# A change to a kernel

A Trainium2 kernel in raw Bass. Each change is traced through the code before it is run; then its result is given, and at the end why.

## The inputs

From the reference program:

~~~python
kernel_name = 'mk_prb_d1_jaxref_r8_b42707'
_drawn_inputs = setup_inputs
def setup_inputs(seed: int=0):
    np.random.seed(seed)
    _w = jnp.asarray
    def _L0_attn_setup():
        import jax, jax.numpy as jnp
        import numpy as np
        B, T, D, R = (4, 256, 128, 32)
        key = jax.random.key(seed)
        kx, ku = jax.random.split(key)
        x = jax.random.normal(kx, (B, T, D), dtype=jnp.float32)
        U = jax.random.normal(ku, (D, R), dtype=jnp.float32) * 0.05
        return {'x': x, 'U': U}
    _L0_attn_in = _L0_attn_setup()
    def _L0_ffn_setup():
        import jax, jax.numpy as jnp
        import numpy as np
        B, S, H = (4, 256, 128)
        E, K = (8, 2)
        I_R, I_S = (4 * H, 8 * H)
        CAP_FACTOR = 1.25
        SCALE = 1.0
        key = jax.random.key(seed)
        ks = jax.random.split(key, 9)
        std = 0.02
        return {'x': jax.random.normal(ks[0], (B, S, H), jnp.float32), 'router_w': std * jax.random.normal(ks[1], (E, H), jnp.float32), 'rg': std * jax.random.normal(ks[2], (E, H, I_R), jnp.float32), 'ru': std * jax.random.normal(ks[3], (E, H, I_R), jnp.float32), 'rd': std * jax.random.normal(ks[4], (E, I_R, H), jnp.float32), 'sg': std * jax.random.normal(ks[5], (H, I_S), jnp.float32), 'su': std * jax.random.normal(ks[6], (H, I_S), jnp.float32), 'sd': std * jax.random.normal(ks[7], (I_S, H), jnp.float32)}
    _L0_ffn_in = _L0_ffn_setup()
    _d = {'L0_attn_x': _L0_attn_in['x'], 'L0_attn_U': _L0_attn_in['U'], 'L0_ffn_router_w': _L0_ffn_in['router_w'], 'L0_ffn_rg': _L0_ffn_in['rg'], 'L0_ffn_ru': _L0_ffn_in['ru'], 'L0_ffn_rd': _L0_ffn_in['rd'], 'L0_ffn_sg': _L0_ffn_in['sg'], 'L0_ffn_su': _L0_ffn_in['su'], 'L0_ffn_sd': _L0_ffn_in['sd']}
    _x0 = _d['L0_attn_x']
    _d['L0_attn_x'] = jax.random.normal(jax.random.fold_in(jax.random.key(seed), 1), (4, 512, 128), dtype=_x0.dtype)
    del _x0
    return _d
def setup_inputs(seed=0):
    import zlib
    import numpy as np
    out = dict(_drawn_inputs(seed))
    spreads = {}
    factors = {'L0_attn_U': 8.0,
     'L0_ffn_router_w': 8.0,
     'L0_ffn_rg': 8.0,
     'L0_ffn_ru': 8.0,
     'L0_ffn_rd': 8.0,
     'L0_ffn_sg': 6.802,
     'L0_ffn_su': 6.762,
     'L0_ffn_sd': 6.765}
    for name, (base, spread) in spreads.items():
        noise = np.random.default_rng([zlib.crc32(name.encode()), seed]).standard_normal(out[name].shape)
        drawn = base * np.exp(spread * noise) if base else spread * noise
        out[name] = jnp.asarray(drawn.astype(out[name].dtype))
    for name, factor in factors.items():
        out[name] = (out[name] * factor).astype(out[name].dtype)
    return out
~~~

## The kernel

This version passes the check below. Parts that the changes do not touch are left out, as marked.

~~~python
from contextlib import ExitStack
import concourse.bass as bass
from concourse import mybir
ALU = mybir.AluOpType
ACT = mybir.ActivationFunctionType
AX_X = mybir.AxisListType.X
F32 = mybir.dt.float32
F32R = mybir.dt.float32r
BF16 = mybir.dt.bfloat16
I32 = mybir.dt.int32
P = 128
LN_EPS = 1e-5
RMS_EPS = 1.1920928955078125e-07
CAP_FACTOR = 1.25
TOP_K = 2
def moe_attention_kernel(nc, x_in, U_in, rw_in, rg_in, ru_in, rd_in, sg_in, su_in, sd_in, out):
    B, S, D = x_in.shape
    R = U_in.shape[1]
    E, _, IR = rg_in.shape
    IS = sg_in.shape[1]
    assert D == P and S == 512 and R == 32 and TOP_K == 2
    T = B * S
    NT = T // P
    TG = S // P
    CAP = max(int(CAP_FACTOR * T / E), 1)
    CR = IR // P
    CS = IS // P
    NO_SLOT = E * CAP
    TAIL = CAP - 2 * P
    assert 0 < TAIL <= P and E <= 8
    PASSES = [(0,), (1, 2, 3)]
    pass_of = [i for i, gs in enumerate(PASSES) for _ in gs]
    assert len(pass_of) == B
    WARMING = 60
    EARLY = B - 1
    RW = D + 2
    XB = 5
    ON_DVE = [2, 3, 2, 2]
    ON_POOL = [1, 0, 1, 1]
    by_pool = [sum(ON_POOL[:g + 1]) for g in range(B)]
    WIDE = range(1, EARLY)
    NR = slice(3 * R, 3 * R + 4 * B)
    SPREAD = ()
    ORDER = [("block", b, c) for b in range(EARLY) for c in range(CS)]
    for e in range(E):
        ORDER += [("expert", e, c) for c in range(CR)]
        if e in SPREAD:
            ORDER.append(("block", B - 1, SPREAD.index(e)))
    ORDER += [("block", B - 1, c) for c in range(len(SPREAD), CS)]
    at = {chunk: q for q, chunk in enumerate(ORDER)}
    FIRST = at["block", WIDE[0], 0]
    SPLIT = [q for q, (kind, i, _) in enumerate(ORDER) if kind == "expert" or i in WIDE]
    nth_split = {q: w for w, q in enumerate(SPLIT)}
    PARTS = 4
    LAG = 3
    JOBS = [("block", b) for b in WIDE] + [("expert", e) for e in range(E)]
    END = at["expert", E - 1, CR - 1]
    CLOSE = END + 2
    def down_step(q):
        return CLOSE if q == END else min(q + LAG, END + 1)
    def chunks_down(step):
        return [q for q in SPLIT if q != END and down_step(q) == step]
    def closing_chunk(job):
        kind, i = job
        return at[kind, i, (CS if kind == "block" else CR) - 1]
    def job_after(step):
        for n, job in enumerate(JOBS[:-1]):
            if down_step(closing_chunk(job)) + 1 == step:
                return n
        return None
    def width(q):
        return S if ORDER[q][0] == "block" else CAP
    DVE_WEIGHTS = 5
    DVE_DOWN_WEIGHTS = 4
    EW = 5
    RD = 4
    slots_dram = nc.dram_tensor("slots_dram", (E * CAP, RW), F32).ap()
    routed_dram = nc.dram_tensor("routed_dram", (2 * T, D), F32).ap()
# ... lines 79 to 81 left out
    with ExitStack() as ctx:
        def sb(name, shape, dt=F32):
            return ctx.enter_context(nc.sbuf_tensor(name, shape, dt))
        def sem(name):
            return ctx.enter_context(nc.semaphore(name))
# ... lines 87 to 133 left out
        std = sb("std", [P, NT])
        rms = sb("rms", [P, NT])
        z = sb("z", [P, NT, E])
        z2 = sb("z2", [P, NT, E])
# ... lines 138 to 154 left out
        sw_raw = sb("sw_raw", [P, 2, IS])
        sw_hi = sb("sw_hi", [P, 2, IS], F32R)
        sw_lo = sb("sw_lo", [P, 2, IS], F32R)
        sd = sb("sd", [P, CS, D])
        assert IS == 2 * IR
        ew_raw = sw_raw[:, :, :].rearrange("p s (m i) -> p s m i", m=2)
        ew_hi = sb("ew_hi", [P, 3, 2, IR], F32R)
        ew_lo = sb("ew_lo", [P, 3, 2, IR], F32R)
        def weights_of(e):
            s = e % EW
            if s < 3:
                return ew_hi[:, s, :, :], ew_lo[:, s, :, :]
            return ew_more[:, s - 3, 0, :, :], ew_more[:, s - 3, 1, :, :]
        rd_raw = sb("rd_raw", [P, 2, CR, D])
        def down_weights_of(e):
            s = e % RD
            if s < 2:
                return rd_hi[:, s, :, :], rd_lo[:, s, :, :]
            return rd_more[:, s - 2, 0, :, :], rd_more[:, s - 2, 1, :, :]
        xg = sb("xg", [P, XB, 3, RW])
        xgT_hi = sb("xgT_hi", [P, 2, CAP], F32R)
        xgT_lo = sb("xgT_lo", [P, 2, CAP], F32R)
        silu = sb("silu", [P, 2, S])
        hid_s = sb("hid_s", [P, CS, S])
        hid_hi = sb("hid_hi", [P, PARTS, S], F32R)
        hid_lo = sb("hid_lo", [P, PARTS, S], F32R)
        assert CS == 2 * TG and B % 2 == 0
        assert CS * D + 2 * CR * D <= T
        sd_hi, sd_lo = [t[:, 0:CS * D].rearrange("p (c d) -> p c d", c=CS) for t in (yL, yR)]
        rd_hi, rd_lo = [t[:, CS * D:CS * D + 2 * CR * D].rearrange("p (s c d) -> p s c d", s=2, c=CR)
                        for t in (yL, yR)]
        turned_out = sb("turned_out", [P, S])
        eo = sb("eo", [P, 2, 3, D])
        with ExitStack() as room:
            probs = room.enter_context(nc.sbuf_tensor("probs", [P, 2, TG, S], F32))
            ysq = room.enter_context(nc.sbuf_tensor("ysq", [P, S], F32))
            norm_parts = room.enter_context(nc.sbuf_tensor("norm_parts", [P, S], F32R))
            lgT = room.enter_context(nc.sbuf_tensor("lgT", [P, S], F32))
        with ExitStack() as room:
            ew_more = room.enter_context(nc.sbuf_tensor("ew_more", [P, 2, 2, 2, IR], F32R))
            rd_more = room.enter_context(nc.sbuf_tensor("rd_more", [P, 2, 2, CR, D], F32R))
        with ExitStack() as room:
            routed = room.enter_context(nc.sbuf_tensor("routed", [P, 2, NT, D], F32))
        bank = [ctx.enter_context(nc.psum_tensor(f"bank{i}", [P, 512], F32)) for i in range(8)]
        gate_b = [bank[0], bank[2]]
        up_ring = [bank[1], bank[3], bank[4]]
        down_b = [bank[4], bank[5]]
        sums_b = bank[5]
        turn_b = [bank[6], bank[7]]
        tokens_b = [bank[6], bank[0], bank[3], bank[0]]
        y_b = [bank[4], bank[6], bank[5], bank[7]]
        assert B * R == P
        norm_b = bank[6]
        first_down_b = down_b[1]
        LR = slice(3 * R, 3 * R + E)
        FIRST_BANKS = [(0, 1), (2, 3), (4, 5), (6, 7), (1, 2), (1, 2), (3, 5), (1, 2)]
        assert len(FIRST_BANKS) == FIRST
        y_kept = turned_out
        BEGUN = 7
        AHEAD = 4
        def y_source(g):
            return y_kept if g == 2 else y_b[g]
        def gate_bank(q):
            return bank[FIRST_BANKS[q][0]] if q < FIRST else gate_b[(q - FIRST) % 2]
        def up_bank(q):
            return bank[FIRST_BANKS[q][1]] if q < FIRST else up_ring[(q - FIRST) % 3]
        rw_ps = bank[7][:, 2 * P:2 * P + E]
        assert 4 * E == P // B
        lg_ps = bank[0][:, :].rearrange("p (j g i) -> p j g i", j=TG, g=B)[:, :, :, 0:E]
        rank_cols = slice(NT * 2 * E, NT * 3 * E)
        rank_ps = bank[0][:, rank_cols].rearrange("p (e t) -> p e t", e=E)
        tot_ps = bank[0][:, NT * 3 * E:NT * 4 * E]
        x_in_s = [sem(f"x_loaded{g}") for g in range(B)]
        x_second_half = sem("x_second_half")
        rw_loaded, U_loaded = sem("rw_loaded"), sem("U_loaded")
        sw_loaded = [sem(f"sw_loaded{h}") for h in range(CS // 2)]
        sd_loaded = sem("sd_loaded")
        ew_loaded = [sem(f"ew_loaded{i}") for i in range(2)]
        rd_loaded = [sem(f"rd_loaded{i}") for i in range(2)]
        xg_loaded = [sem(f"xg_loaded{i}") for i in range(XB)]
        xg_padded = sem("xg_padded")
        slots_emptied = sem("slots_emptied")
        scattered = sem("scattered")
        eo_written = [sem(f"eo_written{i}") for i in range(2)]
        routed_loaded = [[sem(f"routed_loaded{k}{g}") for g in range(B)] for k in range(2)]
        row2_copied = sem("row2_copied")
        routed_zeroed = sem("routed_zeroed")
        out_written = sem("out_written")
        pool_step = sem("pool_step")
        ids_set, ident_set, consts = sem("ids_set"), sem("ident_set"), sem("consts")
        fill_set, fill_zeroed = sem("fill_set"), sem("fill_zeroed")
        ones_set, slot0_set = sem("ones_set"), sem("slot0_set")
        dve_step = sem("dve_step")
        ve_ready = sem("ve_ready")
        root_ready = sem("root_ready")
        rstd_ready, nmr_ready = sem("rstd_ready"), sem("nmr_ready")
        xn_ready = sem("xn_ready")
        xn_ready_act, xn_ready_pool = sem("xn_ready_act"), sem("xn_ready_pool")
        lgT_zeroed = sem("lgT_zeroed")
        rw_turned, rw_hi_s, rw_ready = sem("rw_turned"), sem("rw_hi_s"), sem("rw_ready")
        U_hi_s, U_ready = sem("U_hi_s"), sem("U_ready")
        xnT_turned, xnT_hi_s, xnT_ready = sem("xnT_turned"), sem("xnT_hi_s"), sem("xnT_ready")
        lgT_copied, lg_done = sem("lgT_copied"), sem("lg_done")
        y_kept_s = sem("y_kept_s")
        second_ready, later_ready, ends_ready = sem("second_ready"), sem("later_ready"), sem("ends_ready")
        y_done, y_hi_s, y_ready = sem("y_done"), sem("y_hi_s"), sem("y_ready")
        ysq_ready, n_done, nhi_ready = sem("ysq_ready"), sem("n_done"), sem("nhi_ready")
        norm_split, yL_ready = sem("norm_split"), sem("yL_ready")
        y_lo_s, first_yR = sem("y_lo_s"), sem("first_yR")
        rms_ready = sem("rms_ready")
        m2_ready, e2_asked, e2_ready = sem("m2_ready"), sem("e2_asked"), sem("e2_ready")
        sel_ready, rank_done = sem("sel_ready"), sem("rank_done")
        pos_ready = sem("pos_ready")
        slots_ready = sem("slots_ready")
        score_done, prob_ready = sem("score_done"), sem("prob_ready")
        att_done, att_added = sem("att_done"), sem("att_added")
        sw_hi_s, sw_ready, sw_ready_dve = sem("sw_hi_s"), sem("sw_ready"), sem("sw_ready_dve")
        ew_hi_s, ew_split_dve, ew_split_pool = sem("ew_hi_s"), sem("ew_split_dve"), sem("ew_split_pool")
        rd_hi_s, rd_split_dve, rd_split_pool = sem("rd_hi_s"), sem("rd_split_dve"), sem("rd_split_pool")
        xg_turned, xg_hi_s, xg_ready = sem("xg_turned"), sem("xg_hi_s"), sem("xg_ready")
        gate_done, chunk_done = sem("gate_done"), sem("chunk_done")
        silu_ready, hid_ready = sem("silu_ready"), sem("hid_ready")
        first_down, end_down, turned = sem("first_down"), sem("end_down"), sem("turned")
        sd_hi_s, sd_split = sem("sd_hi_s"), sem("sd_split")
        hid_hi_s, hid_split, parts_used = sem("hid_hi_s"), sem("hid_split"), sem("parts_used")
        out_copied = sem("out_copied")
        block_added, eo_ready = sem("block_added"), sem("eo_ready")
        summed = sem("summed")
        def wait_expert_weights(engine, e):
            if e < DVE_WEIGHTS:
                engine.wait_ge(ew_split_dve, 2 * (e + 1))
            else:
                engine.wait_ge(ew_split_pool, e - DVE_WEIGHTS + 1)
        def wait_expert_down_weights(engine, e):
            if e < DVE_DOWN_WEIGHTS:
                engine.wait_ge(rd_split_dve, e + 1)
            else:
                engine.wait_ge(rd_split_pool, e - DVE_DOWN_WEIGHTS + 1)
        block = ctx.enter_context(nc.Block())
        @block.sync
        def _(sp):
            def load_expert_weights(e, s):
                sp.dma_start(ew_raw[:, s, 0, :], rg_in[e]).then_inc(ew_loaded[s], 16)
                sp.dma_start(ew_raw[:, s, 1, :], ru_in[e]).then_inc(ew_loaded[s], 16)
            def load_down(e, s):
                sp.dma_start(rd_raw[:, s, :, :], rd_in[e].rearrange("(c p) d -> p c d", p=P)
                             ).then_inc(rd_loaded[s], 16)
            def load_slots(e):
                s = e % XB
                rows = slots_dram[e * CAP:(e + 1) * CAP, :]
                sp.dma_start(xg[:, e % XB, 0:2, :], rows[0:2 * P, :].rearrange("(p r) d -> p r d", r=2)
                             ).then_inc(xg_loaded[s], 16)
                sp.dma_start(xg[0:TAIL, e % XB, 2, :], rows[2 * P:CAP, :]).then_inc(xg_loaded[s], 16)
            def load_x(g):
                sp.dma_start(acc[:, TG * g:TG * g + TG, :], x_v[g]).then_inc(x_in_s[g], 16)
            def load_shared(h, first, last):
                cols = slice(2 * P * first, 2 * P * last)
                sp.dma_start(sw_raw[:, 0, cols], sg_in[:, cols]).then_inc(sw_loaded[h], 16)
                sp.dma_start(sw_raw[:, 1, cols], su_in[:, cols]).then_inc(sw_loaded[h], 16)
            for i, loaded in ((0, x_in_s[0]), (2, x_second_half)):
                sp.dma_start(acc[:, i:i + 2, :], x_v[0][:, i:i + 2, :]).then_inc(loaded, 16)
            load_x(1)
            load_shared(0, 0, 1)
            for g in range(2, B):
                load_x(g)
# ... lines 320 to 326 left out
            sp.dma_start(slots_dram.rearrange("(p a) d -> p a d", p=P),
                         fill[:, :].rearrange("p (o d) -> p o d", o=1).to_broadcast([P, E * CAP // P, RW])
                         ).then_inc(slots_emptied, 16)
            sp.dma_start(sd[:, :, :], sd_in.rearrange("(c p) d -> p c d", p=P)).then_inc(sd_loaded, 16)
# ... lines 331 to 333 left out
            sp.dma_start(row2[:, :, 2:RW], xn).then_inc(row2_copied, 16)
            sp.wait_ge(sw_ready, CS // 2 - 1)
            sp.wait_ge(sw_ready_dve, 1)
            for e in range(2):
                load_expert_weights(e, e)
                load_down(e, e)
            sp.dma_start(routed_dram.rearrange("(p a) d -> p a d", p=P),
                         fill[:, 2:RW].rearrange("p (o d) -> p o d", o=1).to_broadcast([P, 2 * T // P, D])
                         ).then_inc(routed_zeroed, 16)
            def next_expert_weights(e):
                wait_expert_weights(sp, e - 2)
                load_expert_weights(e, e % 2)
            def next_down(e):
                wait_expert_down_weights(sp, e - 2)
                load_down(e, e % 2)
            def next_slots(e):
                before = e - XB
                sp.wait_ge(eo_written[before % 2], 48 * (before // 2 + 1))
                load_slots(e)
            def load_routed(k):
                for g in range(B):
                    sp.dma_start(routed[:, k, TG * g:TG * g + TG, :].rearrange("p t d -> p (t d)"), routed_v[k, g]
                                 ).then_inc(routed_loaded[k][g], 16)
# ... lines 357 to 388 left out
        def _(pool):
            steps = [0]
            def after(ins):
                steps[0] += 1
                ins.then_inc(pool_step, 1)
                pool.wait_ge(pool_step, steps[0])
            G = nc.gpsimd
# ... lines 396 to 412 left out
            after(G.tensor_tensor(minus_lo[:, :], lo_pairs[:, 0:1], lo_pairs[:, 1:2], ALU.add))
            G.tensor_scalar(minus_lo[:, :], minus_lo[:, :], -1.0, None, ALU.mult)
            G.affine_select(out=seg[:, :].rearrange("p (e t) -> p e t", e=E),
                            in_=ones_f[:, 0:E * NT].rearrange("p (e t) -> p e t", e=E),
# ... lines 417 to 422 left out
            def split_shared(i):
                cols = slice(2 * P * i, 2 * P * (i + 1))
                pool.wait_ge(sw_hi_s, i + 1)
                G.tensor_tensor(sw_lo[:, :, cols], sw_raw[:, :, cols], sw_hi[:, :, cols].bitcast(F32),
                                ALU.subtract).then_inc(sw_ready, 1)
            def normalize(g):
                t = TG * g + ON_DVE[g]
                pool.wait_ge(rstd_ready, pass_of[g] + 1)
                G.tensor_scalar(xn[:, t, :], acc[:, t, :], mv[:, t, 0:1], rstd[:, 0, t:t + 1],
                                ALU.subtract, ALU.mult).then_inc(xn_ready_pool, 1)
            normalize(0)
            split_shared(0)
# ... lines 435 to 442 left out
            normalize(3)
            after(G.tensor_tensor(std[:, :], ve[:, 0, :], rstd[:, 0, :], ALU.mult))
            G.tensor_tensor(rms[:, :], std[:, :], rstd[:, 1, :], ALU.mult).then_inc(rms_ready, 1)
            split_shared(3)
            def route_places():
                pool.wait_ge(later_ready, 1)
                after(G.tensor_scalar(later_i[:, :], later[:, :], float(T), None, ALU.mult))
                G.tensor_tensor(row1[:, :, 1].bitcast(I32), place_i[:, 0, :], later_i[:, :], ALU.add)
                after(G.tensor_tensor(row2[:, :, 1].bitcast(I32), place_i[:, 1, :], later_i[:, :], ALU.subtract))
            def route_gap():
                pool.wait_ge(m2_ready, 1)
                after(G.tensor_tensor(gap[:, :], m2[:, :], m1[:, :], ALU.subtract))
                G.tensor_scalar(gap[:, :], gap[:, :], -87.5, None, ALU.max).then_inc(e2_asked, 1)
            def route_weights():
                pool.wait_ge(e2_ready, 1)
                after(G.tensor_scalar(row1[:, :, 0], th[:, :], -0.5, 0.5, ALU.mult, ALU.add))
                after(G.tensor_tensor(row2[:, :, 0], row1[:, :, 0], e2[:, :], ALU.mult))
            route_gap()
            pool.wait_ge(second_ready, 1)
            G.tensor_scalar(ends[:, :, :], experts[:, :, :], float(CAP), float(CAP), ALU.mult, ALU.add
                            ).then_inc(ends_ready, 1)
            route_places()
# ... lines 465 to 476 left out
            def split_weights(e):
                pool.wait_ge(ew_hi_s, 2 * (e + 1))
                hi, lo = weights_of(e)
                G.tensor_tensor(lo, ew_raw[:, e % 2, :, :], hi.bitcast(F32), ALU.subtract).then_inc(ew_split_pool, 1)
            def split_down_weights(e):
                pool.wait_ge(rd_hi_s, e + 1)
                hi, lo = down_weights_of(e)
                G.tensor_tensor(lo, rd_raw[:, e % 2, :, :], hi.bitcast(F32), ALU.subtract).then_inc(rd_split_pool, 1)
            def write_routed(e):
                pool.wait_ge(eo_ready, e + 1)
                for r in range(3):
                    n = P if r < 2 else TAIL
                    G.indirect_dma_start(
                        routed_dram, bass.IndirectOffsetOnAxis(xg[0:n, e % XB, r, 1:2].bitcast(I32), 0),
                        eo[0:n, e % 2, r, :], None,
                        bounds_check=2 * T - 1, oob_is_err=False).then_inc(eo_written[e % 2], 16)
# ... lines 493 to 500 left out
        def _(act):
            C = nc.scalar
            def root_of(gs):
                ts = slice(TG * gs[0], TG * (gs[-1] + 1))
                act.wait_ge(ve_ready, pass_of[gs[0]] + 1)
                C.activation(root[:, :, ts], ve[:, :, ts], ACT.Sqrt, scale=0.25).then_inc(root_ready, 1)
            def normalize(g):
                act.wait_ge(nmr_ready, pass_of[g] + 1)
                for t in range(TG * g + ON_DVE[g] + ON_POOL[g], TG * g + TG):
                    last = C.activation(xn[:, t, :], acc[:, t, :], ACT.Identity, bias=nmr[:, t:t + 1],
                                        scale=rstd[:, 0, t:t + 1])
                last.then_inc(xn_ready_act, 1)
            def turned_hi(g):
                act.wait_ge(xnT_turned, g + 1)
                C.copy(xnT_hi[:, S * g:S * g + S], tokens_b[g][:, :]).then_inc(xnT_hi_s, 1)
            def y_hi(g):
                cols = slice(S * g, S * g + S)
                C.copy(yL[0:3 * R, cols], y_source(g)[0:3 * R, :])
                C.copy(yR[0:3 * R, cols], y_source(g)[0:3 * R, :]).then_inc(y_hi_s, 1)
            def keep_y():
                act.wait_ge(y_done, 3)
                C.copy(y_kept[0:3 * R, :], y_b[2][0:3 * R, :]).then_inc(y_kept_s, 1)
            def square_y(g):
                own, copy = slice(R * g, R * g + R), slice(R * min(g, 2), R * min(g, 2) + R)
                if g == 2:
                    act.wait_ge(y_kept_s, 1)
                else:
                    act.wait_ge(y_done, g + 1)
                C.activation(ysq[own, :], y_source(g)[copy, :], ACT.Square).then_inc(ysq_ready, 1)
            def copy_logits(g):
                act.wait_ge(y_done, g + 1)
                C.copy(lgT[R * g:R * g + E, :], y_b[g][LR, :]).then_inc(lgT_copied, 1)
            def n_hi():
                act.wait_ge(n_done, 1)
                C.copy(norm_parts[NR, :], norm_b[NR, :]).then_inc(nhi_ready, 1)
            def n_left(g):
                act.wait_ge(norm_split, 1)
                C.activation(yL[NR, S * g:S * g + S], norm_parts[NR, :].bitcast(F32), ACT.Identity,
                             bias=first_two[g][NR, :], scale=last_two[g][NR, :]).then_inc(yL_ready, 1)
            def first_n_right():
                C.activation(yR[NR, 0:S], norm_parts[NR, :].bitcast(F32), ACT.Identity,
                             bias=last_two[0][NR, :], scale=first_two[0][NR, :]).then_inc(first_yR, 1)
            def exps(b, js=range(TG)):
                for j in js:
                    t = TG * b + j
                    act.wait_ge(score_done, t + 1)
                    if j == 0 and b >= 2:
                        act.wait_ge(att_done, 2 * (b - 1))
                    C.activation(probs[:, b % 2, j, :], bank[j][:, :], ACT.Exp, scale=2.0
                                 ).then_inc(prob_ready, 1)
            def silu_chunk(q):
                act.wait_ge(gate_done, q + 1)
                if q >= 2:
                    act.wait_ge(hid_ready, q - 1)
                n = width(q)
                C.activation(silu[:, q % 2, 0:n], gate_bank(q)[:, 0:n], ACT.Silu).then_inc(silu_ready, 1)
            def split_hi(q):
                w, n = nth_split[q], width(q)
                act.wait_ge(hid_ready, q + 1)
                if w >= PARTS:
                    act.wait_ge(parts_used, w - PARTS + 1)
                C.copy(hid_hi[:, w % PARTS, 0:n], up_bank(q)[:, 0:n]).then_inc(hid_hi_s, 1)
            def copy_out(job):
                q = closing_chunk(JOBS[job])
                act.wait_ge(parts_used, nth_split[q] + 1)
                act.wait_ge(turned, job)
                C.copy(turned_out[:, 0:width(q)], sums_b[:, 0:width(q)]).then_inc(out_copied, 1)
            def round_weights(e, w):
                if w == 0:
                    act.wait_ge(ew_loaded[e % 2], 32 * (e // 2 + 1))
                    if e >= EW:
                        act.wait_ge(chunk_done, at["expert", e - EW, CR - 1] + 1)
                    elif e >= 3:
                        act.wait_ge(att_done, 2 * B)
                C.copy(weights_of(e)[0][:, w, :], ew_raw[:, e % 2, w, :]).then_inc(ew_hi_s, 1)
            def round_down_weights(e):
                act.wait_ge(rd_loaded[e % 2], 16 * (e // 2 + 1))
                if e >= RD:
                    act.wait_ge(parts_used, nth_split[at["expert", e - RD, CR - 1]] + 1)
                elif e >= 2:
                    act.wait_ge(y_ready, B - 1)
                    act.wait_ge(lg_done, 1)
                C.copy(down_weights_of(e)[0], rd_raw[:, e % 2, :, :]).then_inc(rd_hi_s, 1)
            def slots_hi(e):
                act.wait_ge(xg_turned, e + 1)
                if e >= 2:
                    act.wait_ge(chunk_done, at["expert", e - 2, CR - 1] + 1)
                C.copy(xgT_hi[:, e % 2, :], turn_b[0][:, 0:CAP]).then_inc(xg_hi_s, 1)
            def round_shared(i):
                cols = slice(2 * P * i, 2 * P * (i + 1))
                act.wait_ge(sw_loaded[i], 32)
                C.copy(sw_hi[:, :, cols], sw_raw[:, :, cols]).then_inc(sw_hi_s, 1)
# ... lines 593 to 687 left out
        def _(dve):
            steps = [0]
            V = nc.vector
            def mark(ins):
                steps[0] += 1
                ins.then_inc(dve_step, 1)
            def settle():
                dve.wait_ge(dve_step, steps[0])
            def then(ins):
                mark(ins)
                settle()
# ... lines 699 to 702 left out
                V.memset(half[R * g:R * g + R, 4 * g:4 * g + 4], -0.5)
                if g > 0:
                    V.memset(half[R * g:R * g + R, 0:4 * g], 0.0)
                if g < B - 1:
                    V.memset(half[R * g:R * g + R, 4 * g + 4:4 * B], 0.0)
            V.memset(row1[:, :, RW:RW + 1], 1.0)
            dve.wait_ge(ids_set, 1)
            V.tensor_copy(e_ids[:, :], e_ids_i[:, :])
            V.tensor_copy(slot0[:, :, :], slot0_i[:, :, :]).then_inc(slot0_set, 1)
            def stats_of(g):
                dve.wait_ge(x_in_s[g], 16)
                for t in range(TG * g, TG * g + TG):
                    if t == 2:
                        dve.wait_ge(x_second_half, 16)
                    last = V.bn_stats(stats[:, t, :], acc[:, t, :])
                mark(last)
            def variances_of(gs):
                settle()
                ts = slice(TG * gs[0], TG * (gs[-1] + 1))
                for t in range(ts.start, ts.stop):
                    last = V.bn_aggr(mv[:, t, :], stats[:, t, :])
                then(last)
                V.tensor_scalar(ve[:, 0, ts], mv[:, ts, 1], LN_EPS, None, ALU.add)
                V.tensor_scalar(ve[:, 1, ts], mv[:, ts, 1], 1.0 + RMS_EPS, LN_EPS * RMS_EPS, ALU.mult, ALU.add
                                ).then_inc(ve_ready, 1)
            def split_router():
                dve.wait_ge(rw_hi_s, 1)
                V.tensor_tensor(rw_lo, rw_ps, rw_hi.bitcast(F32), ALU.subtract).then_inc(rw_ready, 1)
            def rstd_of(gs):
                ts = slice(TG * gs[0], TG * (gs[-1] + 1))
                n = pass_of[gs[0]] + 1
                dve.wait_ge(root_ready, n)
                then(V.reciprocal(nw_a[:, :, ts], root[:, :, ts]))
                then(V.tensor_tensor(nw_b[:, :, ts], nw_a[:, :, ts], ve[:, :, ts], ALU.mult))
                then(V.scalar_tensor_tensor(out=nw_c[:, :, ts], in0=nw_b[:, :, ts], scalar=0.25,
                                            in1=root[:, :, ts], op0=ALU.mult, op1=ALU.add))
                V.reciprocal(rstd[:, :, ts], nw_c[:, :, ts]).then_inc(rstd_ready, 1)
                dve.wait_ge(rstd_ready, n)
                V.scalar_tensor_tensor(out=nmr[:, ts], in0=mv[:, ts, 0], scalar=-1.0, in1=rstd[:, 0, ts],
                                       op0=ALU.mult, op1=ALU.mult).then_inc(nmr_ready, 1)
            def normalize(g):
                for t in range(TG * g, TG * g + ON_DVE[g]):
                    last = V.tensor_scalar(xn[:, t, :], acc[:, t, :], mv[:, t, 0:1], rstd[:, 0, t:t + 1],
                                           ALU.subtract, ALU.mult)
                last.then_inc(xn_ready, 1)
            def turned_lo(g):
                cols = slice(S * g, S * g + S)
                dve.wait_ge(xnT_hi_s, g + 1)
                V.tensor_tensor(xnT_lo[:, cols], tokens_b[g][:, :], xnT_hi[:, cols].bitcast(F32),
                                ALU.subtract).then_inc(xnT_ready, 1)
            def per_token(ap):
                return ap.rearrange("p (t o) -> p t o", o=1).to_broadcast([P, NT, E])
            ids = e_ids[:, :].rearrange("p (o e) -> p o e", o=1).to_broadcast([P, NT, E])
            def route_logits():
                dve.wait_ge(lg_done, 1)
                then(V.tensor_tensor(z[:, :, :].rearrange("p (g j) e -> p j g e", g=B),
                                     lg_ps,
                                     rms[:, :].rearrange("p (g j o) -> p j g o", g=B, o=1
                                                         ).to_broadcast([P, TG, B, E]), ALU.mult))
                mark(V.tensor_reduce(m1[:, :], z[:, :, :], AX_X, ALU.max))
            def route_first():
                settle()
                then(V.tensor_tensor(key[:, :, :], z[:, :, :], per_token(m1[:, :]), ALU.is_lt))
                then(V.scalar_tensor_tensor(out=z2[:, :, :], in0=key[:, :, :], scalar=float(E), in1=ids,
                                            op0=ALU.mult, op1=ALU.add))
                then(V.tensor_reduce(i1, z2[:, :, :], AX_X, ALU.min))
                mark(V.tensor_tensor(chosen[:, 0, :, :], ids, per_token(i1), ALU.is_equal))
            def route_next():
                settle()
                then(V.scalar_tensor_tensor(out=z2[:, :, :], in0=chosen[:, 0, :, :], scalar=-1e38, in1=z[:, :, :],
                                            op0=ALU.mult, op1=ALU.add))
                V.tensor_reduce(m2[:, :], z2[:, :, :], AX_X, ALU.max).then_inc(m2_ready, 1)
                dve.wait_ge(m2_ready, 1)
                mark(V.tensor_tensor(key[:, :, :], z2[:, :, :], per_token(m2[:, :]), ALU.is_lt))
            def route_second():
                settle()
                then(V.scalar_tensor_tensor(out=z2[:, :, :], in0=key[:, :, :], scalar=float(E), in1=ids,
                                            op0=ALU.mult, op1=ALU.add))
                V.tensor_reduce(i2, z2[:, :, :], AX_X, ALU.min).then_inc(second_ready, 1)
            def route_chosen():
                dve.wait_ge(second_ready, 1)
                then(V.tensor_tensor(chosen[:, 1, :, :], ids, per_token(i2), ALU.is_equal))
                V.tensor_tensor(sel[:, :, :], chosen[:, 0, :, :], chosen[:, 1, :, :], ALU.add
                                ).then_inc(sel_ready, 1)
            def route_order():
                V.tensor_tensor(later[:, :], i1, i2, ALU.is_gt).then_inc(later_ready, 1)
            def copy_last_logits():
                dve.wait_ge(lgT_zeroed, 1)
                dve.wait_ge(y_done, B)
                V.tensor_copy(lgT[R * (B - 1):R * (B - 1) + E, :], y_b[B - 1][LR, :]).then_inc(lgT_copied, 1)
            def route_slots():
                flat = lambda a: a.rearrange("p e t -> p (e t)")
                dve.wait_ge(rank_done, 1)
                then(V.tensor_tensor_scan(flat(incl[:, :, :]), seg[:, :], tot_ps, 0.0, ALU.mult, ALU.add))
                V.tensor_tensor(pos[:, :, :], incl[:, :, :], rank_ps, ALU.add).then_inc(pos_ready, 1)
                dve.wait_ge(pos_ready, 1)
                every = pos[:, :, :].rearrange("p e t -> p t e").rearrange("p (o t) e -> p o t e", o=1)
                then(V.tensor_tensor(pick[:, :, :, :], chosen[:, :, :, :], every.to_broadcast([P, 2, NT, E]), ALU.mult))
                then(V.tensor_reduce(slot_f[:, :, :], pick[:, :, :, :], AX_X, ALU.add))
                dve.wait_ge(ends_ready, 1)
                then(V.tensor_tensor(over[:, :, :], slot_f[:, :, :], ends[:, :, :], ALU.is_ge))
                V.scalar_tensor_tensor(out=slot_i[:, :, :], in0=over[:, :, :], scalar=float(NO_SLOT),
                                       in1=slot_f[:, :, :], op0=ALU.mult, op1=ALU.max).then_inc(slots_ready, 1)
            def y_lo(g):
                cols = slice(S * g, S * g + S)
                ps = y_source(g)
                dve.wait_ge(y_hi_s, g + 1)
                V.tensor_tensor(yR[R:2 * R, cols], ps[R:2 * R, :], yL[R:2 * R, cols].bitcast(F32),
                                ALU.subtract)
                V.tensor_tensor(yL[2 * R:3 * R, cols], ps[2 * R:3 * R, :],
                                yR[2 * R:3 * R, cols].bitcast(F32), ALU.subtract).then_inc(y_lo_s, 1)
            def n_lo():
                dve.wait_ge(nhi_ready, 1)
                V.scalar_tensor_tensor(out=norm_parts[NR, :], in0=norm_parts[NR, :].bitcast(F32),
                                       scalar=minus_lo[NR, 0:1], in1=norm_b[NR, :],
                                       op0=ALU.mult, op1=ALU.add).then_inc(norm_split, 1)
            def n_right(g):
                dve.wait_ge(norm_split, 1)
                V.tensor_scalar(yR[NR, S * g:S * g + S], norm_parts[NR, :].bitcast(F32),
                                first_two[g][NR, :], last_two[g][NR, :], ALU.mult, ALU.add
                                ).then_inc(y_ready, 1)
            def add_attention(b, h):
                dve.wait_ge(att_done, 2 * b + h + 1)
                o = down_b[h][:, 0:2 * (D + 1)].rearrange("p (r c) -> p r c", r=2)
                t = TG * b + 2 * h
                then(V.reciprocal(rden[:, t:t + 2], o[:, :, D]))
                for r in range(2):
                    last = V.scalar_tensor_tensor(out=acc[:, t + r, :], in0=o[:, r, 0:D],
                                                  scalar=rden[:, t + r:t + r + 1], in1=acc[:, t + r, :],
                                                  op0=ALU.mult, op1=ALU.add)
                last.then_inc(att_added, 1)
            def mult_chunk(q):
                kind, i, c = ORDER[q]
                n, up = width(q), up_bank(q)
                dve.wait_ge(silu_ready, q + 1)
                dve.wait_ge(chunk_done, q + 1)
                hid = up[:, 0:n] if q in nth_split else hid_s[:, c, :]
                V.tensor_tensor(hid, up[:, 0:n], silu[:, q % 2, 0:n], ALU.mult).then_inc(hid_ready, 1)
            def split_lo(q):
                w, n = nth_split[q], width(q)
                dve.wait_ge(hid_hi_s, w + 1)
                V.tensor_tensor(hid_lo[:, w % PARTS, 0:n], up_bank(q)[:, 0:n],
                                hid_hi[:, w % PARTS, 0:n].bitcast(F32), ALU.subtract).then_inc(hid_split, 1)
            def split_weights(e, w):
                dve.wait_ge(ew_hi_s, 2 * e + w + 1)
                hi, lo = weights_of(e)
                V.tensor_tensor(lo[:, w, :], ew_raw[:, e % 2, w, :], hi[:, w, :].bitcast(F32), ALU.subtract
                                ).then_inc(ew_split_dve, 1)
            def split_down_weights(e):
                dve.wait_ge(rd_hi_s, e + 1)
                hi, lo = down_weights_of(e)
                V.tensor_tensor(lo, rd_raw[:, e % 2, :, :], hi.bitcast(F32), ALU.subtract).then_inc(rd_split_dve, 1)
            def slots_lo(e):
                dve.wait_ge(xg_hi_s, e + 1)
                V.tensor_tensor(xgT_lo[:, e % 2, :], turn_b[0][:, 0:CAP],
                                xgT_hi[:, e % 2, :].bitcast(F32), ALU.subtract).then_inc(xg_ready, 1)
            def block_sum(b):
                if b == 0:
                    dve.wait_ge(first_down, 1)
                    source = first_down_b
                else:
                    dve.wait_ge(turned, JOBS.index(("block", b)) + 1)
# ... lines 865 to 868 left out
            def expert_out(e):
                dve.wait_ge(turned, JOBS.index(("expert", e)) + 1)
                if e >= 2:
                    dve.wait_ge(eo_written[e % 2], 48 * (e // 2))
                V.tensor_tensor(eo[:, e % 2, :, :], turn_b[1][:, 0:3 * D].rearrange("p (r d) -> p r d", r=3),
                                xg[:, e % XB, :, 0:1].to_broadcast([P, 3, D]), ALU.mult).then_inc(eo_ready, 1)
            def end_block_sum(h):
                dve.wait_ge(end_down, h + 1)
                t = TG * (B - 1) + 2 * h
                a = acc[:, t:t + 2, :].rearrange("p t d -> p (t d)")
                V.tensor_tensor(a, (turn_b[0], sums_b)[h][:, 0:2 * D], a, ALU.add).then_inc(block_added, 1)
            def add_routed(k, g):
                if g < B - 1:
                    dve.wait_ge(block_added, g + 1)
                dve.wait_ge(routed_loaded[k][g], 16)
                ts = slice(TG * g, TG * g + TG)
                V.tensor_tensor(acc[:, ts, :], routed[:, k, ts, :], acc[:, ts, :], ALU.add).then_inc(summed, 1)
# ... lines 886 to 911 left out
            copy_last_logits()
            dve.wait_ge(rms_ready, 1)
            route_logits()
            mult_chunk(5)
# ... lines 916 to 941 left out
            for q in range(FIRST, len(ORDER)):
# ... lines 943 to 978 left out
                elif kind == "expert" and c == 1 and i + 1 < E:
                    slots_lo(i + 1)
                elif kind == "block" and i == B - 1 and c >= CS - 3:
                    add_routed(0, c - (CS - 3))
            add_routed(0, B - 1)
            dve.wait_ge(summed, B)
# ... lines 985 to 990 left out
        def _(pe):
            M = nc.tensor.matmul
            def parts(o, w_hi, w_lo, m_hi, m_lo):
                M(o, w_hi, m_hi, start=True, stop=False)
                M(o, w_hi, m_lo, start=False, stop=False)
                return M(o, w_lo, m_hi, start=False, stop=True)
            def warm(n):
                with pe.Fori(0, n, 5):
                    for _ in range(5):
                        M(bank[0][:, 0:P], ones_bf[:, :], ones_bf[:, :], start=True, stop=True)
            def turn(g):
# ... lines 1002 to 1006 left out
                elif g == 2:
                    pe.wait_ge(hid_ready, 2)
                elif g == 3:
                    pe.wait_ge(xnT_ready, 2)
# ... lines 1011 to 1014 left out
            def turn_logits():
                pe.wait_ge(lgT_copied, B)
                pe.wait_ge(xnT_ready, B)
                for j in range(TG):
                    last = nc.tensor.transpose(bank[0][:, P * j:P * j + P], lgT[:, P * j:P * j + P], ident[:, :])
                last.then_inc(lg_done, 1)
            def project(g):
# ... lines 1022 to 1027 left out
                else:
                    pe.wait_ge(hid_ready, g + 1)
                parts(y_b[g][0:3 * R + E, :], UW_hi[:, :], UW_lo[:, :], xnT_hi[:, cols], xnT_lo[:, cols]
                      ).then_inc(y_done, 1)
            def norms():
                pe.wait_ge(ysq_ready, B)
                M(norm_b[NR, :], half[:, :], ysq[:, :], start=True, stop=True).then_inc(n_done, 1)
            def scores(b):
# ... lines 1036 to 1041 left out
                if b == 0:
                    pe.wait_ge(pos_ready, 1)
                for j in range(TG):
                    if b == 0:
                        pe.wait_ge(hid_ready, CS)
                    else:
                        pe.wait_ge(prob_ready, TG * (b - 1) + j + 1)
                    M(bank[j][:, :], yL[0:NR.stop, S * b + P * j:S * b + P * j + P],
                      yR[0:NR.stop, S * b:S * b + S], start=True, stop=True).then_inc(score_done, 1)
            def attend(b, h):
                pe.wait_ge(prob_ready, TG * (b + 1))
                if b >= 1:
                    pe.wait_ge(att_added, 2 * (b - 1) + h + 1)
                elif h == 0:
                    pe.wait_ge(y_lo_s, 1)
                else:
                    pe.wait_ge(block_added, 1)
                for i in range(2 * h, 2 * h + 2):
                    for j in range(TG):
                        last = M(down_b[h][:, (D + 1) * (i % 2):(D + 1) * (i % 2 + 1)],
                                 probs[:, b % 2, j, P * i:P * i + P], xn_ones[:, TG * b + j, :],
                                 start=(j == 0), stop=(j == TG - 1))
                last.then_inc(att_done, 1)
            def ranks():
                pe.wait_ge(sel_ready, 1)
                pe.wait_ge(slot0_set, 1)
                s = sel[:, :, :].rearrange("p t e -> p e t")
                M(rank_ps, tri[:, :], s, start=True, stop=False)
                M(rank_ps, ones_bf[0:1, :], slot0[0:1, :, :], start=False, stop=True)
                M(tot_ps.rearrange("p (e t) -> p e t", e=E), ones_bf[:, :], s, start=True, stop=True).then_inc(rank_done, 1)
            def up_chunk(q, w_hi, w_lo, m_hi, m_lo, between=None, last_part=None):
                n, up = width(q), up_bank(q)
                if q == 4:
                    pe.wait_ge(hid_ready, 1)
                elif q == 6:
                    pe.wait_ge(xnT_ready, 3)
                elif q in (5, 7):
                    pe.wait_ge(silu_ready, q - (q == 7))
                elif q >= FIRST:
                    pe.wait_ge(silu_ready, q - 1)
                gate = gate_bank(q)[:, 0:n]
                M(gate, w_hi(0), m_hi, start=True, stop=False)
                M(gate, w_hi(0), m_lo, start=False, stop=False)
                if last_part is not None:
                    last_part()
                M(gate, w_lo(0), m_hi, start=False, stop=True).then_inc(gate_done, 1)
                if between is not None:
                    between()
                if q == 3:
                    pe.wait_ge(rw_ready, 1)
                elif q == 4:
                    pe.wait_ge(silu_ready, 2)
                elif q in (5, 7):
                    pe.wait_ge(hid_ready, q - (q == 7))
                elif q == 6:
                    pe.wait_ge(y_kept_s, 1)
                elif q < FIRST:
                    pass
                elif q < FIRST + 2:
                    pe.wait_ge(hid_ready, FIRST)
                elif q == FIRST + 2:
                    pe.wait_ge(att_added, 2 * B - 1)
                elif q - 3 in nth_split:
                    pe.wait_ge(hid_split, nth_split[q - 3] + 1)
                else:
                    pe.wait_ge(hid_ready, q - 2)
                parts(up[:, 0:n], w_hi(1), w_lo(1), m_hi, m_lo).then_inc(chunk_done, 1)
            def first_chunk():
                w_hi, w_lo = sw_hi[:, :, 0:P], sw_lo[:, :, 0:P]
                m_hi, m_lo = xnT_hi[:, 0:S], xnT_lo[:, 0:S]
                gate, up = gate_bank(0)[:, :], up_bank(0)[:, :]
                pe.wait_ge(sw_hi_s, 1)
                pe.wait_ge(xnT_hi_s, 1)
                M(gate, w_hi[:, 0, :], m_hi, start=True, stop=False)
                M(up, w_hi[:, 1, :], m_hi, start=True, stop=False)
                pe.wait_ge(sw_ready, 1)
                M(gate, w_lo[:, 0, :], m_hi, start=False, stop=False)
                M(up, w_lo[:, 1, :], m_hi, start=False, stop=False)
                pe.wait_ge(xnT_ready, 1)
                M(gate, w_hi[:, 0, :], m_lo, start=False, stop=True).then_inc(gate_done, 1)
                M(up, w_hi[:, 1, :], m_lo, start=False, stop=True).then_inc(chunk_done, 1)
            def up_of_block(b, c, between=None):
                pe.wait_ge(xnT_ready, b + 1)
                last_part = None
                if b == 0 and c // 2 == 2:
                    pe.wait_ge(sw_hi_s, 3)
                    last_part = lambda: pe.wait_ge(sw_ready_dve, 1)
                elif b == 0:
                    pe.wait_ge(sw_ready, min(c // 2 + 1, 3))
                up_chunk(at["block", b, c], lambda m: sw_hi[:, m, P * c:P * c + P],
                         lambda m: sw_lo[:, m, P * c:P * c + P],
                         xnT_hi[:, S * b:S * b + S], xnT_lo[:, S * b:S * b + S], between, last_part)
            def down_tile(o, i, cs=range(CS)):
                for c in cs:
                    last = M(o, hid_s[:, c, P * i:P * i + P], sd[:, c, :],
                             start=(c == 0), stop=(c == CS - 1))
                return last
            def begin_first_down():
                pe.wait_ge(sd_loaded, 16)
                pe.wait_ge(hid_ready, CS - 1)
                down_tile(first_down_b[:, 0:D], 0, range(BEGUN))
            def down_first_tiles():
                pe.wait_ge(hid_ready, CS)
                down_tile(first_down_b[:, 0:D], 0, range(BEGUN, CS))
                for i in range(1, TG - 1):
                    down_tile(first_down_b[:, D * i:D * i + D], i)
            def down_last_tile(cs):
                i = TG - 1
                last = down_tile(first_down_b[:, D * i:D * i + D], i, cs)
                if CS - 1 in cs:
                    last.then_inc(first_down, 1)
            def down_end_block():
                b = B - 1
                first, second = turn_b[0], sums_b
                pe.wait_ge(xg_ready, E)
                pe.wait_ge(hid_ready, at["block", b, CS - 2])
                down_tile(first[:, 0:D], 0, range(CS - 2))
                pe.wait_ge(out_copied, len(JOBS))
                down_tile(second[:, 0:D], 2, range(CS - 2))
                pe.wait_ge(hid_ready, at["block", b, CS - 1] + 1)
                down_tile(first[:, 0:D], 0, range(CS - 2, CS))
                down_tile(first[:, D:2 * D], 1).then_inc(end_down, 1)
                down_tile(second[:, 0:D], 2, range(CS - 2, CS))
                down_tile(second[:, D:2 * D], 3).then_inc(end_down, 1)
            def down_chunk(q):
                kind, i, c = ORDER[q]
                w, n = nth_split[q], width(q)
                job = JOBS.index((kind, i))
                if kind == "block":
                    w_hi, w_lo, close = sd_hi[:, c, :], sd_lo[:, c, :], c == CS - 1
                    pe.wait_ge(sd_split, 1)
                else:
                    hi, lo = down_weights_of(i)
                    w_hi, w_lo, close = hi[:, c, :], lo[:, c, :], c == CR - 1
                    wait_expert_down_weights(pe, i)
                if job == 0 and c == 0:
                    pe.wait_ge(att_added, 2 * B)
                elif c == 0:
                    pe.wait_ge(out_copied, job)
                pe.wait_ge(hid_split, w + 1)
                M(sums_b[:, 0:n], w_hi, hid_hi[:, w % PARTS, 0:n], start=(c == 0), stop=False)
                M(sums_b[:, 0:n], w_hi, hid_lo[:, w % PARTS, 0:n], start=False, stop=False)
                M(sums_b[:, 0:n], w_lo, hid_hi[:, w % PARTS, 0:n], start=False, stop=close).then_inc(parts_used, 1)
            def turn_out(job):
                pe.wait_ge(out_copied, job + 1)
                if job == 0:
                    pe.wait_ge(y_ready, B - 1)
                else:
                    kind, i = JOBS[job - 1]
                    if kind == "block":
                        pe.wait_ge(block_added, i + 1)
                    else:
                        pe.wait_ge(eo_ready, i + 1)
                for i in range(TG if JOBS[job][0] == "block" else 3):
                    last = nc.tensor.transpose(turn_b[1][:, P * i:P * i + P],
                                               turned_out[:, P * i:P * i + P], ident[:, :])
                last.then_inc(turned, 1)
            def turn_slots(e):
                pe.wait_ge(xg_loaded[e % XB], 32 * (e // XB + 1))
                if e == 0:
                    pe.wait_ge(y_ready, B - 1)
                else:
                    pe.wait_ge(xg_ready, e)
                for r in range(3):
                    last = nc.tensor.transpose(turn_b[0][:, P * r:P * r + P], xg[:, e % XB, r, 2:RW], ident[:, :])
                last.then_inc(xg_turned, 1)
            def up_of_expert(e, c):
                wait_expert_weights(pe, e)
                pe.wait_ge(xg_ready, e + 1)
                hi, lo = weights_of(e)
                up_chunk(at["expert", e, c], lambda m: hi[:, m, P * c:P * c + P],
                         lambda m: lo[:, m, P * c:P * c + P], xgT_hi[:, e % 2, :], xgT_lo[:, e % 2, :])
# ... lines 1214 to 1241 left out
            scores(0)
            down_last_tile(range(AHEAD, CS))
            scores(1)
            attend(0, 0)
# ... lines 1246 to 1271 left out
_INS = ['L0_attn_x', 'L0_attn_U', 'L0_ffn_router_w', 'L0_ffn_rg', 'L0_ffn_ru', 'L0_ffn_rd',
        'L0_ffn_sg', 'L0_ffn_su', 'L0_ffn_sd']
_OUTS = [((4, 512, 128), 'float32')]
def kernel(**inputs):
# ... lines 1276 to 1281 left out
    for name in _INS:
        a = _np.ascontiguousarray(inputs[name])
        arrays[f"in_{name}_dram"] = a
        args.append(nc.dram_tensor(f"in_{name}_dram", a.shape, _mybir.dt.from_np(a.dtype), kind="ExternalInput").ap())
    for i, (shape, dtype) in enumerate(_OUTS):
        dt = _mybir.dt.from_np(_np.dtype(dtype))
        args.append(nc.dram_tensor(f"out_{i}_dram", shape, dt, kind="ExternalOutput").ap())
# ... lines 1289 to 1293 left out
~~~

## The check

Each version is built for the chip and then run in the instruction-level simulator with its race detector on. The run must end, and the outputs must be finite and agree with the reference within bounds. A version can fail by a data race, a semaphore race, a deadlock, NaN or inf, wrong values, a read of memory that it has not written, or a refusal by the build. The simulator fills memory that was never written with NaN and refuses most reads of bytes that still belong to an earlier tile.

## Change 1, to the kernel above

~~~diff
--- before.py
+++ after.py
@@ -1138,8 +1138,10 @@
                 return last
             def begin_first_down():
                 pe.wait_ge(sd_loaded, 16)
-                pe.wait_ge(hid_ready, CS - 1)
-                down_tile(first_down_b[:, 0:D], 0, range(BEGUN))
+                pe.wait_ge(hid_ready, BEGUN - 1)
+                down_tile(first_down_b[:, 0:D], 0, range(BEGUN - 1))
+                pe.wait_ge(hid_ready, BEGUN)
+                down_tile(first_down_b[:, 0:D], 0, [BEGUN - 1])
             def down_first_tiles():
                 pe.wait_ge(hid_ready, CS)
                 down_tile(first_down_b[:, 0:D], 0, range(BEGUN, CS))
~~~

### Trace

1. The diff has one hunk, in `begin_first_down`. `pe.wait_ge(hid_ready, CS - 1)` becomes `pe.wait_ge(hid_ready, BEGUN - 1)`. The seven products `range(BEGUN)` become `range(BEGUN - 1)`, then a wait for `BEGUN`, then `[BEGUN - 1]`. It touches semaphore `hid_ready`, SBUF `hid_s` and `sd`, and PSUM `first_down_b[:, 0:D]`.

2. Numbers. IS is 1024, so CS = 8 and BEGUN = 7. The old wait was 7. The new waits are 6 before chunks 0 to 5, and 7 before chunk 6. `first_down_b = down_b[1]` is `bank[5]`, columns 0 to 127.

3. Accumulation flags: does the split spoil the group? `down_tile` uses `start=(c == 0)` and `stop=(c == CS - 1)`. The first call gives start at c=0 and none at 1 to 5. The second call gives c=6 with start False. `down_first_tiles` later adds c=7 with stop. The sequence of products is unchanged, so the sum is the same.

4. Are the `hid_s` operands written in time? `mult_chunk(q)` writes `hid_s[:, c, :]` for block 0, which is not in SPLIT because WIDE is 1 and 2. It increments `hid_ready` by 1 on the vector queue in chunk order. Value 6 covers chunks 0 to 5, and value 7 covers chunk 6. The last trip, c=7, still waits for CS = 8. The reads of `hid_s` are covered, and `sd` is covered by `sd_loaded` at 16. A list is a legal `cs`.

5. Who else uses bank 5? `FIRST_BANKS` gives q=2 the pair (4, 5) and q=6 the pair (3, 5), so `up_bank(6)` is `bank[5]`. `y_b[2]` is also `bank[5]`. It is copied away by `keep_y`, and q=6 waits `y_kept_s` before its up products. The q=2 reader is finished at `hid_ready` 3.

6. The q=6 user: `parts(up...)` writes all 512 columns of bank 5 and increments `chunk_done` to 7. Then `mult_chunk(6)` on VectorE waits `silu_ready` 7 and `chunk_done` 7, reads `up[:, 0:n]` from bank 5, writes `hid_s[:, 6, :]`, and raises `hid_ready` to 7. That increment marks the end of the read.

7. Where does `begin_first_down` stand? The calling lines are left out. In the passing code it waits for 7 on the PE queue, and 7 needs `chunk_done` 7 from that same queue. A call ahead of chunk 6 would have hung, so the call is issued after chunk 6's matmuls. At the new wait of 6, `mult_chunk(6)` may not have started or may be in mid-read.

8. Could another PE wait cover it? `up_chunk(7)` waits `silu_ready` 6 and `hid_ready` 7 - 1 = 6. Neither reaches 7, so it adds nothing. `turn` and `project` show `hid_ready` waits of 2 and g+1, too small. `turn_logits` waits `lgT_copied` B, and that increment precedes `mult_chunk(5)` on VectorE. `scores(0)` waits `hid_ready` CS, but `down_first_tiles` has to precede the `down_last_tile` printed after it, and it follows the beginning. Only `ranks`, through `sel_ready`, could imply 7, if it stood before the call and `mult_chunk(6)` before `route_chosen`. Those orders are in left-out lines.

9. Consequence: the c=0 matmul with start=True overwrites columns 0 to 127 of bank 5 on all partitions while VectorE reads the same bytes as chunk 6's up values. The Trainium skill's page on PSUM says that TensorE writing and VectorE reading one bank and quadrant at once raises a collision error, and that the hardware does not arbitrate. The second wait, at 7, comes after this write and cannot protect it. Wrong `hid_s` chunk 6 values could follow, but the unordered pair is met first.

10. Deadlock: `mult_chunk(6)` depends on chunk 6's gate and up products, both issued earlier, so the wait for 7 ends. `hid_ready` is incremented by VectorE alone in order, so no semaphore race appears.

11. Weighing: flags, operands and progress are sound. The old wait of 7 also guarded the reuse of bank 5, and the new 6 drops that guard. The forecast is a data race in bank 5 between the first down matmul and `mult_chunk(6)`. The remaining doubt is the unseen placement of `ranks`.

Verdict before the run: it fails with a data race (chance of passing: 7 in 100).

### Result

The version failed with a data race.

~~~text
PsumBankConflict: PSUM bank conflict (core 0): DVE READ(bank5) and the earlier PE WRITE(bank5) both use PSUM bank 5, partitions 0-31, and nothing orders them: the earlier instruction is PE instruction #153 and engine DVE is only synchronized with PE instructions through #145.
Prior Instruction I-1734 :  PE Matmult out=[dt.float32@bank5_set:[[512, 128], [1, 128]]] in=[dt.float32@sd_set+128:[[1024, 128], [1, 128]], dt.float32@hid_s_set+512:[[4096, 128], [1, 128]]] start_tensor_calc=False stop_tensor_calc=False tile_size=(128, 128) tile_position=(0, 0) 
Current Instruction I-1104 : DVE TensorTensor wait:S[chunk_done]>=7 out=[dt.float32@hid_s_set+3072:[[4096, 128], [1, 512]]] in=[dt.float32@bank5_set:[[512, 128], [1, 512]], dt.float32@silu_set:[[1024, 128], [1, 512]]] op=AluOpType.mult  update:S[hid_ready]++1
~~~

## Trying a fix

Steps 6, 7 and 9 found this. I-1104 is `mult_chunk(6)`; I-1734, PE #153, is the c=1 product (`sd_set+128`, `hid_s_set+512`), just after step 9's c=0. Ordering through #145 excludes it. Keeping the early start requires chunk 6's up values outside `bank5`.

~~~diff
--- before.py
+++ after.py
@@ -208,5 +208,5 @@
         first_down_b = down_b[1]
         LR = slice(3 * R, 3 * R + E)
-        FIRST_BANKS = [(0, 1), (2, 3), (4, 5), (6, 7), (1, 2), (1, 2), (3, 5), (1, 2)]
+        FIRST_BANKS = [(0, 1), (2, 3), (4, 5), (6, 7), (1, 2), (1, 2), (5, 3), (1, 2)]
         assert len(FIRST_BANKS) == FIRST
         y_kept = turned_out
@@ -1081,9 +1081,12 @@
                     pe.wait_ge(silu_ready, q - 1)
                 gate = gate_bank(q)[:, 0:n]
-                M(gate, w_hi(0), m_hi, start=True, stop=False)
-                M(gate, w_hi(0), m_lo, start=False, stop=False)
-                if last_part is not None:
-                    last_part()
-                M(gate, w_lo(0), m_hi, start=False, stop=True).then_inc(gate_done, 1)
+                if q == 6:
+                    parts(up[:, 0:n], w_hi(1), w_lo(1), m_hi, m_lo).then_inc(chunk_done, 1)
+                else:
+                    M(gate, w_hi(0), m_hi, start=True, stop=False)
+                    M(gate, w_hi(0), m_lo, start=False, stop=False)
+                    if last_part is not None:
+                        last_part()
+                    M(gate, w_lo(0), m_hi, start=False, stop=True).then_inc(gate_done, 1)
                 if between is not None:
                     between()
@@ -1106,5 +1109,8 @@
                 else:
                     pe.wait_ge(hid_ready, q - 2)
-                parts(up[:, 0:n], w_hi(1), w_lo(1), m_hi, m_lo).then_inc(chunk_done, 1)
+                if q == 6:
+                    parts(gate, w_hi(0), w_lo(0), m_hi, m_lo).then_inc(gate_done, 1)
+                else:
+                    parts(up[:, 0:n], w_hi(1), w_lo(1), m_hi, m_lo).then_inc(chunk_done, 1)
             def first_chunk():
                 w_hi, w_lo = sw_hi[:, :, 0:P], sw_lo[:, :, 0:P]
@@ -1140,4 +1146,5 @@
                 pe.wait_ge(sd_loaded, 16)
                 pe.wait_ge(hid_ready, BEGUN - 1)
+                pe.wait_ge(silu_ready, BEGUN)
                 down_tile(first_down_b[:, 0:D], 0, range(BEGUN - 1))
                 pe.wait_ge(hid_ready, BEGUN)
~~~

Chunk 6's gate takes bank 5 and its up values bank 3, in swapped issue order, so each bank keeps its place and wait on the PE queue. `silu_ready` 7 then frees bank 5 before `mult_chunk(6)` need finish; `scores(0)` guards bank 3 with `hid_ready` 8. The new risk is deadlock: chunk 6's gate now follows `y_kept_s` and `between`, whose producers must precede `silu_chunk(6)` on ScalarE. Their likely order favours passing. Chance of passing: 66 in 100.

The patched version passed the check.

The run confirms that the kernel with chunk 6's banks and issue order swapped runs to its end, and that `silu_ready` 7 is enough for bank 5; it was not run on a chip. This cures the fault and keeps the early products. Given up: the chance for `silu_chunk(6)` to overlap the up products. "requires" is too strong: another bank for `first_down_b`, if one is free there, would also separate the two; that was not tried. "Their likely order" guessed at left-out lines, which also hold whatever is passed as `between`. No hunk was tested alone.

## Why change 1 failed

A wait that covers operands may also guard the PSUM bank about to be overwritten. By `FIRST_BANKS` and `down_b`, chunk 6's up product and the first down tile shared `bank[5]`; the old wait, `CS - 1` = 7, protected `mult_chunk(6)`'s read of it.

The result on hardware could be wrong: by the Trainium skill's page on PSUM, the reader in such a collision can get wrong data, and here the bytes overlap too. That is not run.

The trace in hindsight. The forecast was right. Steps 5 to 7 decided it, and they hold. Step 9 named the `c=0` product; the message names chunk 1's, in the same unordered stretch, so the cause stands. Step 7 inferred the call's place from the old wait of 7, a sound argument over left-out lines, and PE #153 against #145 agrees. Step 8 left `ranks` open; the result settles it, since no wait orders the pair. The patched version keeps the wait of 6 and still reuses bank 5, but chunk 6's gate values are there now and `silu_ready` 7 marks the end of their read. That it passes agrees with the unguarded reuse of bank 5 as the fault.

To carry over. When a wait on a semaphore is lowered or removed, check whether the old value also ordered an earlier use of memory that is about to be written, and whether another wait still orders it. In PSUM, compare the users by bank and partitions, not only by bytes.
